# Extra warm-up matmuls on the tensor engine in the early steps of the first attention's batch pipeline

A Trainium2 kernel in raw Bass, reviewed for correctness before it was run.

## The reference

~~~python
import numpy as np
import jax
import jax.numpy as jnp
def _softmax(x, axis=-1):
    return jax.nn.softmax(x, axis=axis)
def _gelu(x):
    return jax.nn.gelu(x, approximate=True)
def _silu(x):
    return jax.nn.silu(x)
def _sigmoid(x):
    return jax.nn.sigmoid(x)
def _layernorm(x, axis=-1, eps=1e-05):
    m = jnp.mean(x, axis=axis, keepdims=True)
    v = jnp.var(x, axis=axis, keepdims=True)
    return (x - m) / jnp.sqrt(v + eps)
def _scatter_add(tgt, idx, src, axis=0):
    return tgt.at[idx].add(src)
def _segment_sum(src, seg, n):
    return jax.ops.segment_sum(src, seg, n)
kernel_name = 'mk_xattn_ffn_d2_seqx_r4_0da4d4'
def setup_inputs(seed: int=0):
    np.random.seed(seed)
    _w = jnp.asarray
    def _rec_inputs():
        import jax
        import jax.numpy as jnp
        _rk = jax.random.key(seed)
        x = -0.0002928 + 1 * jax.random.normal(jax.random.fold_in(_rk, 1), (16, 112, 256), jnp.float32)
        _lenS = 112 - jax.random.randint(jax.random.fold_in(_rk, 7), (16,), 0, max(1, 112 // 4) + 1, jnp.int32)
        _lenS2 = 375 - jax.random.randint(jax.random.fold_in(_rk, 8), (16,), 0, max(1, 375 // 4) + 1, jnp.int32)
        _ctx_1024P = jax.random.normal(jax.random.fold_in(_rk, 11), (16, 16, 256), jnp.float32)
        _ctx_1024c = jax.random.dirichlet(jax.random.fold_in(_rk, 511), 0.3 * jnp.ones((16,), jnp.float32), (16, 375))
        _ctx_1024t = jnp.einsum('bsk,bkd->bsd', _ctx_1024c, _ctx_1024P)
        _ctx_1024t = _ctx_1024t * jax.lax.rsqrt(jnp.mean(jnp.square(_ctx_1024t)) + 1e-12) * 0.953939
        ctx_1024 = 1.43633e-05 + 1.0001 * (_ctx_1024t + 0.3 * jax.random.normal(jax.random.fold_in(_rk, 611), (16, 375, 256), jnp.float32))
        return (x, ctx_1024)
    x, ctx_1024 = _rec_inputs()
    def _L0_xattn_setup():
        import jax, jax.numpy as jnp
        import numpy as np
        D, H = (256, 16)
        DH = D // H
        def _split_heads(z):
            b, t, _ = z.shape
            return z.reshape(b, t, H, DH).transpose(0, 2, 1, 3)
        key = jax.random.key(seed)
        ks = jax.random.split(key, 11)
        b, t, ta = (2, 512, 375)
        s = 1.0 / np.sqrt(D)
        return {'x': jax.random.normal(ks[0], (b, t, D), dtype=jnp.float32), 'xa': jax.random.normal(ks[1], (b, ta, D), dtype=jnp.float32), 'Wqkv': jax.random.normal(ks[2], (D, 3 * D), dtype=jnp.float32) * s, 'bqkv': jax.random.normal(ks[3], (3 * D,), dtype=jnp.float32) * 0.01, 'Wqkv_aux': jax.random.normal(ks[4], (D, 3 * D), dtype=jnp.float32) * s, 'bqkv_aux': jax.random.normal(ks[5], (3 * D,), dtype=jnp.float32) * 0.01, 'Wo': jax.random.normal(ks[6], (D, D), dtype=jnp.float32) * s, 'bo': jax.random.normal(ks[7], (D,), dtype=jnp.float32) * 0.01, 'g': jnp.zeros((H,), dtype=jnp.float32)}
    _L0_xattn_all = _L0_xattn_setup()
    _L0_xattn_in = {k: v for k, v in _L0_xattn_all.items() if k in ('Wqkv', 'bqkv', 'Wqkv_aux', 'bqkv_aux', 'Wo', 'bo', 'g')}
    del _L0_xattn_all
    def _L0_ffn_setup():
        import jax, jax.numpy as jnp
        import numpy as np
        B, S, D, F, E = (2, 256, 256, 512, 8)
        key = jax.random.key(seed)
        ks = jax.random.split(key, 6)
        scale = 0.02
        return {'x': jax.random.normal(ks[0], (B, S, D), dtype=jnp.float32), 'W1': jax.random.normal(ks[1], (E, D, F), dtype=jnp.float32) * scale, 'b1': jnp.zeros((E, F), dtype=jnp.float32), 'W2': jax.random.normal(ks[2], (E, F, D), dtype=jnp.float32) * scale, 'b2': jnp.zeros((E, D), dtype=jnp.float32), 'Wr': jax.random.normal(ks[3], (D, E), dtype=jnp.float32) * scale, 'br': jnp.zeros((E,), dtype=jnp.float32)}
    _L0_ffn_all = _L0_ffn_setup()
    _L0_ffn_in = {k: v for k, v in _L0_ffn_all.items() if k in ('W1', 'b1', 'W2', 'b2', 'Wr', 'br')}
    del _L0_ffn_all
    def _L1_xattn_setup():
        import jax, jax.numpy as jnp
        import numpy as np
        D_MODEL = 256
        B, S = (4, 512)
        key = jax.random.key(seed)
        ks = jax.random.split(key, 10)
        s = 1.0 / np.sqrt(D_MODEL)
        return {'k': jax.random.normal(ks[0], (B, S, D_MODEL), jnp.float32), 'v': jax.random.normal(ks[1], (B, S, D_MODEL), jnp.float32), 'q': jax.random.normal(ks[2], (B, S, D_MODEL), jnp.float32), 'Wk': jax.random.normal(ks[3], (D_MODEL, D_MODEL), jnp.float32) * s, 'Wv': jax.random.normal(ks[4], (D_MODEL, D_MODEL), jnp.float32) * s, 'bv': jnp.zeros((D_MODEL,), jnp.float32), 'Wq': jax.random.normal(ks[5], (D_MODEL, D_MODEL), jnp.float32) * s, 'bq': jnp.zeros((D_MODEL,), jnp.float32), 'Wo': jax.random.normal(ks[6], (D_MODEL, D_MODEL), jnp.float32) * s, 'bo': jnp.zeros((D_MODEL,), jnp.float32)}
    _L1_xattn_all = _L1_xattn_setup()
    _L1_xattn_in = {k: v for k, v in _L1_xattn_all.items() if k in ('Wk', 'Wv', 'bv', 'Wq', 'bq', 'Wo', 'bo')}
    del _L1_xattn_all
    def _L1_ffn_setup():
        import jax, jax.numpy as jnp
        import numpy as np
        key = jax.random.key(seed)
        k1, k2, k3, k4 = jax.random.split(key, 4)
        B, T, M = (4, 512, 256)
        E, F = (16, 1024)
        x = jax.random.normal(k1, (B, T, M), dtype=jnp.float32) * 0.02
        Wg = jax.random.normal(k2, (M, E), dtype=jnp.float32) * 0.02
        w1 = jax.random.normal(k3, (E, M, F), dtype=jnp.float32) * 0.02
        w2 = jax.random.normal(k4, (E, F, M), dtype=jnp.float32) * 0.02
        return {'x': x, 'Wg': Wg, 'w1': w1, 'w2': w2}
    _L1_ffn_all = _L1_ffn_setup()
    _L1_ffn_in = {k: v for k, v in _L1_ffn_all.items() if k in ('Wg', 'w1', 'w2')}
    del _L1_ffn_all
    return {'x': x, 'ctx_1024': ctx_1024, 'L0_xattn_Wqkv': _L0_xattn_in['Wqkv'], 'L0_xattn_bqkv': _L0_xattn_in['bqkv'], 'L0_xattn_Wqkv_aux': _L0_xattn_in['Wqkv_aux'], 'L0_xattn_bqkv_aux': _L0_xattn_in['bqkv_aux'], 'L0_xattn_Wo': _L0_xattn_in['Wo'], 'L0_xattn_bo': _L0_xattn_in['bo'], 'L0_xattn_g': _L0_xattn_in['g'], 'L0_ffn_W1': _L0_ffn_in['W1'], 'L0_ffn_b1': _L0_ffn_in['b1'], 'L0_ffn_W2': _L0_ffn_in['W2'], 'L0_ffn_b2': _L0_ffn_in['b2'], 'L0_ffn_Wr': _L0_ffn_in['Wr'], 'L0_ffn_br': _L0_ffn_in['br'], 'L1_xattn_Wk': _L1_xattn_in['Wk'], 'L1_xattn_Wv': _L1_xattn_in['Wv'], 'L1_xattn_bv': _L1_xattn_in['bv'], 'L1_xattn_Wq': _L1_xattn_in['Wq'], 'L1_xattn_bq': _L1_xattn_in['bq'], 'L1_xattn_Wo': _L1_xattn_in['Wo'], 'L1_xattn_bo': _L1_xattn_in['bo'], 'L1_ffn_Wg': _L1_ffn_in['Wg'], 'L1_ffn_w1': _L1_ffn_in['w1'], 'L1_ffn_w2': _L1_ffn_in['w2']}
def reference(x, ctx_1024, L0_xattn_Wqkv, L0_xattn_bqkv, L0_xattn_Wqkv_aux, L0_xattn_bqkv_aux, L0_xattn_Wo, L0_xattn_bo, L0_xattn_g, L0_ffn_W1, L0_ffn_b1, L0_ffn_W2, L0_ffn_b2, L0_ffn_Wr, L0_ffn_br, L1_xattn_Wk, L1_xattn_Wv, L1_xattn_bv, L1_xattn_Wq, L1_xattn_bq, L1_xattn_Wo, L1_xattn_bo, L1_ffn_Wg, L1_ffn_w1, L1_ffn_w2):
    import jax
    import jax.numpy as jnp
    def _L0_xattn_ref(x, xa, Wqkv, bqkv, Wqkv_aux, bqkv_aux, Wo, bo, g):
        import jax, jax.numpy as jnp
        import numpy as np
        D, H = (256, 16)
        DH = D // H
        def _split_heads(z):
            b, t, _ = z.shape
            return z.reshape(b, t, H, DH).transpose(0, 2, 1, 3)
        qkv = x @ Wqkv + bqkv
        qkv_a = xa @ Wqkv_aux + bqkv_aux
        q, k, v = (_split_heads(c) for c in jnp.split(qkv, 3, axis=-1))
        qa, ka, va = (_split_heads(c) for c in jnp.split(qkv_a, 3, axis=-1))
        scale = 1.0 / jnp.sqrt(jnp.float32(DH))
        dots = jnp.einsum('bhqd,bhkd->bhqk', q, k) * scale
        dots_aux = jnp.einsum('bhqd,bhkd->bhqk', q, ka) * scale
        p = jax.nn.softmax(dots, axis=-1)
        pa = jax.nn.softmax(dots_aux, axis=-1)
        h_main = jnp.einsum('bhqk,bhkd->bhqd', p, v)
        h_aux = jnp.einsum('bhqk,bhkd->bhqd', pa, va)
        gate = jax.nn.sigmoid(g).reshape(1, H, 1, 1)
        out = h_main * (1.0 - gate) + h_aux * gate
        b, _, t, _ = out.shape
        out = out.transpose(0, 2, 1, 3).reshape(b, t, H * DH)
        return out @ Wo + bo
    def _L0_ffn_ref(x, W1, b1, W2, b2, Wr, br):
        import jax, jax.numpy as jnp
        import numpy as np
        B, S, D, F, E = (2, 256, 256, 512, 8)
        router_logits = jnp.einsum('bsd,de->bse', x, Wr) + br
        expert_idx = jnp.argmax(router_logits, axis=-1)
        h = jax.nn.relu(jnp.einsum('bsd,edf->ebsf', x, W1) + b1[:, None, None, :])
        y = jnp.einsum('ebsf,efd->ebsd', h, W2) + b2[:, None, None, :]
        onehot = jax.nn.one_hot(expert_idx, E, dtype=x.dtype)
        out = jnp.einsum('ebsd,bse->bsd', y, onehot)
        return out
    def _L1_xattn_ref(k, v, q, Wk, Wv, bv, Wq, bq, Wo, bo):
        import jax, jax.numpy as jnp
        import numpy as np
        D_MODEL = 256
        B, S = (4, 512)
        kp = jnp.einsum('bsd,ed->bse', k, Wk)
        vp = jnp.einsum('bsd,ed->bse', v, Wv) + bv
        qp = jnp.einsum('bsd,ed->bse', q, Wq) + bq
        scale = 1.0 / jnp.sqrt(jnp.float32(kp.shape[-1]))
        scores = jnp.einsum('bqd,bkd->bqk', qp, kp) * scale
        probs = jax.nn.softmax(scores, axis=-1)
        ctx = jnp.einsum('bqk,bkd->bqd', probs, vp)
        return jnp.einsum('bqd,ed->bqe', ctx, Wo) + bo
    def _L1_ffn_ref(x, Wg, w1, w2):
        import jax, jax.numpy as jnp
        import numpy as np
        d = x.shape[-1]
        xr = x.reshape(-1, d)
        S = xr.shape[0]
        E = Wg.shape[1]
        C = (S + E - 1) // E
        gate = jax.nn.softmax(xr @ Wg, axis=-1)
        idx = jnp.argmax(gate, axis=1)
        gates_s = jnp.take_along_axis(gate, idx[:, None], axis=1)[:, 0]
        onehot = jax.nn.one_hot(idx, E, dtype=jnp.int32)
        loc = jnp.sum((jnp.cumsum(onehot, axis=0) - 1) * onehot, axis=1)
        valid = loc < C
        loc_pad = jnp.minimum(loc, C)
        dispatched = jnp.zeros((E, C + 1, d), dtype=x.dtype).at[idx, loc_pad].set(xr)
        dispatched = dispatched[:, :C]
        h = jax.nn.relu(jnp.einsum('ecm,emf->ecf', dispatched, w1))
        expert_out = jnp.einsum('ecf,efm->ecm', h, w2)
        gathered = expert_out[idx, jnp.minimum(loc, C - 1)]
        combined = gathered * (gates_s * valid.astype(x.dtype))[:, None]
        return combined.reshape(x.shape)
    x = x + _L0_xattn_ref(_layernorm(x, axis=-1), ctx_1024, L0_xattn_Wqkv, L0_xattn_bqkv, L0_xattn_Wqkv_aux, L0_xattn_bqkv_aux, L0_xattn_Wo, L0_xattn_bo, L0_xattn_g)
    x = x + _L0_ffn_ref(_layernorm(x, axis=-1), L0_ffn_W1, L0_ffn_b1, L0_ffn_W2, L0_ffn_b2, L0_ffn_Wr, L0_ffn_br)
    x = x + _L1_xattn_ref(ctx_1024, ctx_1024, _layernorm(x, axis=-1), L1_xattn_Wk, L1_xattn_Wv, L1_xattn_bv, L1_xattn_Wq, L1_xattn_bq, L1_xattn_Wo, L1_xattn_bo)
    x = x + _L1_ffn_ref(_layernorm(x, axis=-1), L1_ffn_Wg, L1_ffn_w1, L1_ffn_w2)
    return x
_drawn_inputs = setup_inputs
def setup_inputs(seed=0):
    import zlib
    import numpy as np
    out = dict(_drawn_inputs(seed))
    spreads = {'L0_xattn_g': (0.0, 0.355),
     'L0_ffn_b1': (0.0, 0.298),
     'L0_ffn_b2': (0.0, 0.1),
     'L0_ffn_br': (0.0, 0.1),
     'L1_xattn_bv': (0.0, 0.1),
     'L1_xattn_bq': (0.0, 0.441),
     'L1_xattn_bo': (0.0, 0.1)}
    factors = {'L0_xattn_bqkv': 7.708,
     'L0_xattn_bqkv_aux': 6.291,
     'L0_xattn_bo': 3.888,
     'L1_ffn_Wg': 4.809,
     'L1_ffn_w1': 5.647,
     'L1_ffn_w2': 4.684}
    for name, (base, spread) in spreads.items():
        noise = np.random.default_rng([zlib.crc32(name.encode()), seed]).standard_normal(out[name].shape)
        drawn = base * np.exp(spread * noise) if base else spread * noise
        out[name] = jnp.asarray(drawn.astype(out[name].dtype))
    for name, factor in factors.items():
        out[name] = (out[name] * factor).astype(out[name].dtype)
    return out
~~~

## The kernel before

This version passed the check below.

Parts that the change does not touch are left out, as marked.

~~~python
import math
from contextlib import ExitStack
import concourse.bass as bass
from concourse import mybir
F32 = mybir.dt.float32
BF16 = mybir.dt.bfloat16
I32 = mybir.dt.int32
ALU = mybir.AluOpType
ACT = mybir.ActivationFunctionType
AX = mybir.AxisListType.X
B, T, D = 16, 112, 256
S = 375
H, DH = 16, 16
KC, NC = 125, 3
CHUNKS = ((0, 128), (128, 128), (256, S - 256))
KV = S + T
EPS = 1e-5
TERMS_Q = (0, 0, 1, 0, 2, 1)
TERMS_K = (0, 1, 0, 2, 0, 1)
NT = len(TERMS_Q)
QK = NT * DH
ROWS = QK + 6
HG = 4
P = 128
E0, F0 = 8, 512
ROW_TILES = B * T // P
TILES = ROW_TILES + E0 - 1
E1, F1 = 16, 1024
C1 = (B * T) // E1
N = B * T
REGION = N + P
ROW0 = D + 1
ROW1 = 2 * D + 2
K_WORDS = H * KV // 2
STACK = K_WORDS + H * T // 2
FIRST = 6
FEW = 5
RING = 2 * F1
assert RING == F1 // P * D
CLEAR_FROM = 4
LATE = B - 3
PROBS = 8
# ... lines 43 to 88 left out
def program(nc, a, out):
    with ExitStack() as ctx:
        g = Shared()
        g.nc = nc
        def sb(name, shape, dt=F32, where=ctx):
            return where.enter_context(nc.sbuf_tensor(name, shape, dt))
        def sem(name):
            handle = nc.alloc_semaphore(name=name)
# ... lines 97 to 100 left out
        def dram(name, shape, dt=F32):
            return nc.dram_tensor(name, shape, dt, kind="Internal").ap()
        def keep_busy(to, times):
            for _ in range(times):
                nc.tensor.matmul(to[:, 0:P], g.ident[:, :], g.ident[:, :], start=True, stop=True)
        g.sb, g.sem, g.dram, g.keep_busy = sb, sem, dram, keep_busy
        g.psum = ctx.enter_context(nc.psum_tensor("psum", [P, 8, 512], F32))
        g.bank = [g.psum[:, k, :] for k in range(8)]
# ... lines 109 to 169 left out
def attention0(nc, a, g_):
    sem, dram, psum, bank, xs, ident, ident16 = g_.sem, g_.dram, g_.psum, g_.bank, g_.xs, g_.ident, g_.ident16
    neg_half, eps = g_.neg_half, g_.eps
    with ExitStack() as phase:
# ... lines 174 to 237 left out
        PAD = P + 2 * T
# ... lines 239 to 656 left out
                            constant()
                        dve.wait_ge(s["scored"], n.count(8, k + 1))
                        if k == 0 and (n - 1).real():
                            dve.wait_ge(s["msplit"], n.count(4))
                        pair, h = side(n) + 2 - 2 * (k % 2), 2 * k
                        nc.vector.tensor_reduce(neg_max[:, 0, h:h + 2], psum[0:T, pair:pair + 2, 0:S], AX, ALU.max, negate=True)
                        nc.vector.tensor_reduce(neg_max[:, 1, h:h + 2], psum[0:T, pair:pair + 2, S:KV], AX, ALU.max, negate=True).then_inc(s["max_done"], 1)
                    if (b - 4).real() and not (b - 2).real():
                        if k == 1 and b.c != B + 3:
                            r.stats(dve, b - 4, xs, s["x1_ready"])
                        if k == 5:
                            r.norm(dve, b - 4, xs)
                if (b - 2).real():
                    n = b - 2
                    dve.wait_ge(s["max_done"], n.count(8, 8))
                    if (n - 1).real():
                        dve.wait_ge(s["mt_mm"], n.count())
                    nc.vector.tensor_copy(max_parts[:, :, 0, :], neg_max[:, :, :]).then_inc(s["msplit"], 1)
                    dve.wait_ge(s["msplit"], n.count(4, 1))
                    nc.vector.tensor_tensor(max_rest[:, :, :], neg_max[:, :, :], max_parts[:, :, 0, :], ALU.subtract).then_inc(s["msplit"], 1)
                    dve.wait_ge(s["msplit"], n.count(4, 2))
                    nc.vector.tensor_copy(max_parts[:, :, 1, :], max_rest[:, :, :]).then_inc(s["msplit"], 1)
                    dve.wait_ge(s["msplit"], n.count(4, 3))
                    nc.vector.tensor_tensor(max_parts[:, :, 2, :], max_rest[:, :, :], max_parts[:, :, 1, :], ALU.subtract).then_inc(s["msplit"], 1)
                if (b - 4).real() and (b - 2).real():
                    r.stats(dve, b - 4, xs, s["x1_ready"])
                if (b - 3).real():
                    normalise(b - 3, 0)
                    if b.c == B + 1:
                        r.norm(dve, b - 4, xs)
                    normalise(b - 3, 1)
                if (b - 4).real() and (b - 2).real() and b.c != B + 1:
                    r.norm(dve, b - 4, xs)
                if (b + 1).real() and b.c != 2:
                    ln(b + 1)
                if b.c == 1:
                    gates()
                if (b - 4).real():
                    r.choose(dve, b - 4, r.bias[:, :])
                if b.real():
                    if (b - 1).real():
                        dve.wait_ge(s["low_done"], b.count(2))
                    dve.wait_ge(s["high_done"], b.count(6, 1))
                    rest_k(b, 1)
                if (b - 4).real() and b.c != B + 2:
                    r.place_rows(dve, b - 4)
                    r.place_done(b - 4)
                if b.real():
                    dve.wait_ge(s["high_done"], b.count(6, 5))
                    rest_qk(b)
                    dve.wait_ge(s["high_done"], b.count(6, 6))
                    rest_k(b, 0)
                if b.c == 2:
                    ln(b + 1)
                if b.c == 0:
                    dve.wait_ge(s["rest_done"], 6)
                    dve.wait_ge(s["mid_done"], 1)
                    nc.vector.tensor_copy(k_parts[0][:, 1, :, :], k_rest[:, :, :]).then_inc(s["mid_done"], 1)
                    dve.wait_ge(s["mid_done"], 2)
                    dve.wait_ge(s["low_done"], 1)
                    nc.vector.tensor_tensor(k_parts[0][:, 2, :, :], k_rest[:, :, :], k_parts[0][:, 1, :, :], ALU.subtract).then_inc(s["low_done"], 1)
                    limit()
                if (b - 3).real():
                    n = b - 3
                    dve.wait_ge(s["wo_mm"], n.count(1, 1))
                    dve.wait_ge(s["xc_ready"], n.count(1, 1))
                    row = xs[:, n.at(), :].rearrange("t o d -> t (o d)")
                    nc.vector.tensor_tensor(row, bank[1][0:T, 0:D], row, ALU.add).then_inc(s["x1_ready"], 1)
                if b.c == B + 2:
                    r.stats(dve, b - 3, xs, s["x1_ready"])
                    r.place_rows(dve, b - 4)
                    r.place_done(b - 4)
                    dve.wait_ge(s["b1_mm"], 1)
                    nc.vector.tensor_copy(g_.b1[:, :, :], bank[0][:, 0:E0 * (F0 // P)].rearrange("p (e f) -> p e f", e=E0)).then_inc(s["b1_made"], 1)
                if b.c == B + 1:
                    dve.wait_ge(s["table_made"], 4)
                    dve.wait_ge(s["totals"], 1)
                    nc.vector.tensor_tensor(nexts_i[:, :], bank[2][0:1, 0:E0], table["regions"], ALU.add).then_inc(s["nexts_ready"], 1)
                if b.c == B + 3:
                    lay_out()
            unrolled_steps(dve, step)
        @block.tensor
        def _(pe):
            pe.wait_ge(s["consts"], 6)
            g_.keep_busy(bank[6], 12)
            def turn_bias():
                pe.wait_ge(s["bias_made"], 1)
                for h in range(2):
                    last = nc.tensor.transpose(bank[7][:, 3 * h:3 * h + 3], bias_turned[:, h, :], ident[0:3, 0:3])
                last.then_inc(s["bias_mm"], 1)
            def turn_constants():
                pe.wait_ge(s["bv_mix"], 1)
                for h in range(2):
                    last = nc.tensor.transpose(bank[3][:, h * T:(h + 1) * T], bv_mix[:, h * P:(h + 1) * P], ident[0:T, 0:T])
                last.then_inc(s["bv_mm"], 1)
            def constant_row():
                pe.wait_ge(s["bv_t"], 1)
                pe.wait_ge(s["o_loaded"], 32)
                for h in range(2):
                    last = nc.tensor.matmul(bank[3][0:T, 0:D], bv_t[:, h, :], wo[:, h, :], start=(h == 0), stop=(h == 1))
                last.then_inc(s["c_mm"], 1)
            def turn(n, u):
                pe.wait_ge(s["pv_out"], n.count(2, u + 1))
                for g in range(2):
                    for o in range(2):
                        k = 2 * g + o
                        last = nc.tensor.transpose(bank[6 + u][0:T, k * P:(k + 1) * P], pv[u][:, g, o, :], ident[:, :])
                last.then_inc(s["turned_mm"], 1)
            def turn_back(n, u):
                pe.wait_ge(s["mixed_made"], n.count(2, u + 1))
                nc.tensor.transpose(bank[6 + u][:, 0:T], mixed_rows[:, u, :], ident[0:T, 0:T]).then_inc(s["mixed_mm"], 1)
            def max_scores(n, k):
                if k == 0:
                    pe.wait_ge(s_stack[n.third], n.turn(192, 192, 3))
                    if (n + 1).real():
                        pe.wait_ge(s["rest_done"], n.count(6, 11))
                if k == 1:
                    if (n + 1).real():
                        pe.wait_ge(s["rest_done"], n.count(6, 12))
                    pe.wait_ge(s["v_ready"], n.count(3, 3))
                    if (n - 2).real():
                        pe.wait_ge(s["x1_ready"], (n - 2).count(1, 1))
                if k >= 2:
                    pe.wait_ge(s["max_done"], n.count(8, k - 1))
                for j in range(2):
                    h = 2 * k + j
                    rows = min(P, (H - h) * T)
                    last = nc.tensor.matmul(bank[side(n) + 2 - 2 * (k % 2) + j][0:rows, 0:KV], q_flat[n.third][0:QK, h * T:h * T + rows],
                                            k_stack[n.third][0:QK, h, :], start=True, stop=True)
                last.then_inc(s["scored"], 1)
            def logits(n, k):
                g, c = k // 4, k % 4
                if k < 2 and (n - 2).real():
                    if k == 0:
                        pe.wait_ge(*r.logits_read(n - 2))
                    elif (n - 2).c < LATE:
                        pe.wait_ge(*r.counts_read(n - 2))
                deep = 3 if n.c == B - 1 else 2
                if k >= deep:
                    pe.wait_ge(s["exp_done"], n.count(16, k - deep + 1))
                lo, keys = (S, T) if c == 0 else CHUNKS[c - 1]
                for j in range(4):
                    h = 4 * g + j
                    first = h * KV + lo
                    wide = min(P, H * KV - first)
                    last = nc.tensor.matmul(key_bank(n, k)[0:wide, j * T:(j + 1) * T], k_flat[n.third][:, first:first + wide],
                                            q_stack[n.third][:, h, :], start=True, stop=True)
                last.then_inc(s["logits_mm"], 1)
            def values(n, k):
                g, c = k // 4, k % 4
                pe.wait_ge(s["exp_done"], n.count(16, k + 1))
                if k in (0, 8) and (n - 1).real():
                    pe.wait_ge(s["mixed_ready"], (n - 1).count(2, k // 8 + 1))
                keys, chunk, o = (T, 3, 0) if c == 0 else (CHUNKS[c - 1][1], c - 1, 1)
                for j in range(4):
                    h = 4 * g + j
                    col = (2 * (g % 2) + o) * T
                    last = nc.tensor.matmul(bank[6 + g // 2][32 * j:32 * j + 32, col:col + T], v[n.parity][0:keys, chunk, h, :],
                                            probs[k % PROBS][0:keys, j, :], start=(c <= 1), stop=(c == 0 or c == 3))
                last.then_inc(s["pv_done"], 1)
            def total(n):
                pe.wait_ge(r.s["placing"], n.count(3, 1))
                to = bank[7 if n.c == B - 1 else 2]
                nc.tensor.matmul(to[0:1, 0:E0], r.ones[:, 0:1], g_.acc[1 - n.parity][:, :], start=True, stop=True).then_inc(s["totals"], 1)
            def turn_context(b, h):
                for c, (lo, keys) in enumerate(CHUNKS):
                    last = nc.tensor.transpose(bank[home(b) + 1 + h][:, lo:lo + keys], ctx_in[b.parity][0:keys, c, h * P:(h + 1) * P],
                                               ident[0:keys, 0:keys])
                return last
            def keys_of(b, h):
                for a_ in range(2):
                    last = nc.tensor.matmul(bank[home(b) + (0, 3)[h]][:, 0:S], w_p[:, a_, 2, h, :], ct[b.parity][:, a_, :],
                                            start=(a_ == 0), stop=(a_ == 1))
                last.then_inc(s[f"ka{h}_mm"], 1)
            def first_logits(n):
                if n.c == 0:
                    pe.wait_ge(s["sides_ready"], 16)
                if n.c == 1:
                    pe.wait_ge(s["others_ready"], 32)
                pe.wait_ge(s_mr[n.parity], n.turn(16, 16))
                logits(n, 0)
                logits(n, 1)
            def slots(b):
                n, ahead = b - 3, b - 2
                def keys(first, end):
                    if n.real():
                        for k in range(first, end):
                            logits(n, k)
                def maxima(first, end):
                    if ahead.real():
                        for k in range(first, end):
                            max_scores(ahead, k)
                def sums(first, end):
                    if n.real():
                        for k in range(first, end):
                            values(n, k)
                if n.c == B - 2:
                    first_logits(n)
                if n.c == 0:
                    maxima(0, 2)
                    pe.wait_ge(s["inv_gate_ready"], 9)
                    first_logits(n)
                if n.c == B - 1:
                    keys(2, 4)
                    total(b - 5)
                    for k in range(0, 12, 2):
                        sums(k, k + 2)
                        keys(k + 4, k + 6)
                    sums(12, 16)
                    return
                for half in range(2):
                    l, m, v_ = 2 + 7 * half, 4 * half, 7 * half
                    keys(l, l + 1)
                    if n.c > 0 or half:
                        maxima(m, m + 1)
                    keys(l + 1, l + 2)
                    if n.c > 0 or half:
                        maxima(m + 1, m + 2)
                    keys(l + 2, l + 3)
                    sums(v_, v_ + 3)
                    keys(l + 3, l + 5)
                    maxima(m + 2, m + 4)
                    keys(l + 5, l + 7)
                    sums(v_ + 3, v_ + 7)
                sums(14, 16)
            def values_of(n, c):
                to = 4 if n.c == 0 else 0
                for h in range(2):
                    if c < 2:
                        last = nc.tensor.matmul(bank[to][:, c * D:(c + 1) * D], ct[n.parity][:, h, c * P:(c + 1) * P],
                                                w_aux[:, h, D:2 * D], start=(h == 0), stop=(h == 1))
                    elif c == 2:
                        last = nc.tensor.matmul(bank[to + 1][0:CHUNKS[2][1], 0:D], ct[n.parity][:, h, 2 * P:S], w_aux[:, h, D:2 * D],
                                                start=(h == 0), stop=(h == 1))
                    else:
                        last = nc.tensor.matmul(bank[to + 1][0:T, D:2 * D], xt[n.parity][:, h, :], w_x[:, h, 2 * D:3 * D],
                                                start=(h == 0), stop=(h == 1))
                if c % 2 == 1:
                    last.then_inc(s["v01_mm" if c == 1 else "v23_mm"], 1)
            def queries_of(b, h):
                for o in range(2):
                    for a_ in range(2):
                        last = nc.tensor.matmul(bank[home(b) + 2][:, (2 * h + o) * T:(2 * h + o + 1) * T], w_p[:, a_, 1 - o, h, :],
                                                xt[b.parity][:, a_, :], start=(a_ == 0), stop=(a_ == 1))
                if h == 1:
                    last.then_inc(s["qk_mm"], 1)
            def turn_rows(b):
                for h in range(2):
                    last = nc.tensor.transpose(bank[home(b)][:, h * T:(h + 1) * T], xn[b.parity][:, h * P:(h + 1) * P], ident[0:T, 0:T])
                last.then_inc(s["xt_mm"], 1)
            def turn_maxima(n):
                pe.wait_ge(s["msplit"], n.count(4, 4))
                pe.wait_ge(s["max_done"], n.count(8, 8))
                nc.tensor.transpose(bank[side(n) + 3][0:QK, 256:256 + T // 2].bitcast(BF16), max_parts[:, :, :, :].rearrange("t s k h -> t (s k h)"),
                                    ident16[0:T, 0:T]).then_inc(s["mt_mm"], 1)
            def third_step(b):
                n, v_n = b - 2, b - 1
                pe.wait_ge(s["rest_done"], 6)
                pe.wait_ge(s_ctx[b.parity], b.turn(32, 32))
                turn_context(b, 1)
                pe.wait_ge(s["xn_ready"], b.count(1, 1))
                turn_rows(b)
                turn_context(b, 0).then_inc(s["ct_mm"], 1)
                turn_constants()
                max_scores(n, 0)
                max_scores(n, 1)
                pe.wait_ge(s["xt_ready"], b.count(1, 1))
                values_of(v_n, 0)
                values_of(v_n, 1)
                max_scores(n, 2)
                pe.wait_ge(s["ct_ready"], b.count(2, 1))
                values_of(v_n, 2)
                max_scores(n, 3)
                values_of(v_n, 3)
                max_scores(n, 4)
                constant_row()
                max_scores(n, 5)
                pe.wait_ge(s["c_ready"], 1)
                keys_of(b, 1)
                max_scores(n, 6)
                pe.wait_ge(s["ct_ready"], b.count(2, 2))
                queries_of(b, 0)
                max_scores(n, 7)
                queries_of(b, 1)
                pe.wait_ge(s["v_ready"], v_n.count(3, 1))
                keys_of(b, 0)
                turn_maxima(n)
                g_.keep_busy(bank[6], 5)
            def step(b):
                if b.c == 2:
                    third_step(b)
                    return
                slots(b)
                if b.real():
                    if (b - 2).real():
                        pe.wait_ge(s["max_done"], (b - 2).count(8, 7))
                    pe.wait_ge(s_ctx[b.parity], b.turn(32, 32))
                    turn_context(b, 1)
                if (b - 4).real() and not (b - 2).real():
                    r.turn(pe, b - 4, ident)
                if b.real():
                    pe.wait_ge(s["xn_ready"], b.count(1, 1))
                    if (b - 2).real():
                        pe.wait_ge(s["max_done"], (b - 2).count(8, 8))
                    turn_rows(b)
                    turn_context(b, 0).then_inc(s["ct_mm"], 1)
                    if b.c == 0:
                        turn_bias()
                        g_.keep_busy(bank[6], 3)
                if (b - 2).real():
                    turn_maxima(b - 2)
                if (b - 3).real():
                    turn(b - 3, 0)
                    turn(b - 3, 1)
                    if b.c == B + 2:
                        pe.wait_ge(s["nexts_ready"], 1)
                    if b.c > B:
                        g_.keep_busy(bank[2], 7 if b.c == B + 1 else 2)
                if (b - 1).real():
                    n = b - 1
                    if n.c == 0:
                        pe.wait_ge(s["wv_loaded"], 32)
                    if b.real():
                        pe.wait_ge(s["xt_ready"], b.count(1, 1))
                        pe.wait_ge(s["ct_ready"], b.count(2, 1))
                    else:
                        pe.wait_ge(s["max_done"], (b - 2).count(8, 8))
                    values_of(n, 0)
                    values_of(n, 1)
                    values_of(n, 2)
                    if (b - 4).real():
                        r.turn(pe, b - 4, ident)
                    values_of(n, 3)
                elif (b - 2).real():
                    r.turn(pe, b - 4, ident)
                if (b - 4).real():
                    r.score(pe, b - 4)
                if (b - 3).real():
                    turn_back(b - 3, 0)
                    if b.c > B:
                        g_.keep_busy(bank[2], 2)
                    turn_back(b - 3, 1)
                    if b.c == B + 1:
                        first_logits(b - 2)
                    if b.c > B + 1:
                        g_.keep_busy(bank[2], 2)
                if b.real():
                    pe.wait_ge(s["xt_ready"], b.count(1, 1))
                    pe.wait_ge(s["ct_ready"], b.count(2, 2))
                    if (b - 2).real():
                        pe.wait_ge(s["mt_ready"], (b - 2).count(1, 1))
                    if b.c == 0:
                        pe.wait_ge(s["w_made"], 2)
                    keys_of(b, 1)
                    if b.c == 0:
                        pe.wait_ge(s["w_made"], 6)
                    queries_of(b, 0)
                    if (b - 4).real():
                        r.count(pe, b - 4)
                    queries_of(b, 1)
                if b.real():
                    if (b - 1).real():
                        pe.wait_ge(s["v_ready"], (b - 1).count(3, 1))
                    keys_of(b, 0)
                if b.real() and (b - 2).real():
                    first_logits(b - 2)
                if (b - 3).real():
                    n = b - 3
                    if (b - 1).real():
                        pe.wait_ge(s["v_ready"], (b - 1).count(3, 3))
                    pe.wait_ge(s["mixed_ready"], n.count(2, 2))
                    for h in range(2):
                        last = nc.tensor.matmul(bank[1][0:T, 0:D], mixed[:, h, :], wo[:, h, :], start=(h == 0), stop=(h == 1))
                    last.then_inc(s["wo_mm"], 1)
                if (b - 4).real() and not b.real():
                    if b.c == B + 3:
                        g_.keep_busy(bank[6], 4)
                    if b.c == B + 1:
                        pe.wait_ge(s["mt_ready"], B)
                    r.count(pe, b - 4)
                    if b.c == B:
                        g_.keep_busy(bank[2], 4)
                    if b.c == B + 2:
                        pe.wait_ge(g_.s_b1, 16)
                        nc.tensor.transpose(bank[0][:, 0:E0 * (F0 // P)], g_.b1_rows[:, :], ident[0:E0 * (F0 // P), 0:E0 * (F0 // P)]).then_inc(s["b1_mm"], 1)
                        g_.keep_busy(bank[4], 8)
                    if b.c == B + 3:
                        total(b - 4)
                        g_.keep_busy(bank[4], 24)
            unrolled_steps(pe, step)
def batch_routing(nc, g, phase, experts, region, tag, scores, scored, counts, acc, expd=None, deep=2):
    def sb(name, shape, dt=F32):
        return g.sb(f"{tag}_{name}", shape, dt, phase)
    r = Shared()
    r.number = sb("number", [T, B])
    r.down = sb("down", [T, experts])
    r.before = sb("before", [T, T], BF16)
    r.ones = sb("ones", [T, T], BF16)
    r.logits = sb("logits", [T, experts])
    r.best = sb("best", [T, 1])
    r.cand = sb("cand", [T, experts])
    r.first = sb("first", [T, 1])
    r.onehot = sb("onehot", [T, experts], BF16)
    r.mine = sb("mine", [T, experts])
    r.over = sb("over", [T, 1])
    r.start = sb("start", [T, 1])
    r.place = sb("place", [T, 1])
    r.place_i = [sb(f"place_i{p}", [T, 1], I32) for p in range(deep)]
    def place(n):
        return n.parity if deep == 2 else n.quarter
    s = {n: g.sem(f"{tag}_{n}") for n in "made steps chosen started counted placed placing over pool_turns".split()}
    scattered = [g.sem(f"{tag}_scattered{p}") for p in range(deep)]
    r.s, r.scattered = s, scattered
    CHOICE, PLACING = 4, 3
    def constants(pool):
        nc.gpsimd.iota(r.number[:, :], [[T, B]], base=0, channel_multiplier=1,
                       allow_small_or_imprecise_dtypes=True).then_inc(s["made"], 1)
        nc.gpsimd.iota(r.down[:, :], [[-1, experts]], base=experts, channel_multiplier=0,
                       allow_small_or_imprecise_dtypes=True).then_inc(s["made"], 1)
        nc.gpsimd.memset(r.ones[:, :], 1.0).then_inc(s["made"], 1)
        nc.gpsimd.memset(r.before[:, :], 1.0).then_inc(s["made"], 1)
        pool.wait_ge(s["made"], 4)
        nc.gpsimd.affine_select(out=r.before[:, :], in_=r.before[:, :], compare_op=ALU.is_gt, fill=0.0, base=0,
                                pattern=[[1, T]], channel_multiplier=-1).then_inc(s["made"], 1)
        nc.gpsimd.memset(acc[0][:, :], 0.0).then_inc(s["made"], 1)
        pool.wait_ge(s["made"], 6)
    def choose_negated(dve, n):
        if not n.looped() and n.c == 0:
            dve.wait_ge(s["made"], 6)
        dve.wait_ge(scored, n.count(1, 1))
        if (n - 1).real():
            dve.wait_ge(expd, (n - 1).count(1, 1))
        nc.vector.tensor_reduce(r.best[:, :], scores(n), AX, ALU.min).then_inc(s["steps"], 1)
        dve.wait_ge(s["steps"], n.count(3, 1))
        nc.vector.scalar_tensor_tensor(out=r.cand[:, :], in0=scores(n), scalar=r.best[:, :], in1=r.down[:, :],
                                       op0=ALU.is_le, op1=ALU.mult).then_inc(s["steps"], 1)
        dve.wait_ge(s["steps"], n.count(3, 2))
        nc.vector.tensor_reduce(r.first[:, :], r.cand[:, :], AX, ALU.max).then_inc(s["steps"], 1)
        dve.wait_ge(s["steps"], n.count(3, 3))
        nc.vector.tensor_scalar(r.onehot[:, :], r.down[:, :], r.first[:, :], None, ALU.is_equal).then_inc(s["chosen"], 1)
        nc.vector.tensor_scalar(r.start[:, :], r.first[:, :], -float(region), float(experts * region), ALU.mult, ALU.add).then_inc(s["started"], 1)
    def choose(dve, n, bias):
        if not n.looped() and n.c == 0:
            dve.wait_ge(s["made"], 6)
        dve.wait_ge(scored, n.count(1, 1))
        nc.vector.tensor_tensor(r.logits[:, :], scores(n), bias, ALU.add).then_inc(s["steps"], 1)
        dve.wait_ge(s["steps"], n.count(CHOICE, 1))
        nc.vector.tensor_reduce(r.best[:, :], r.logits[:, :], AX, ALU.max).then_inc(s["steps"], 1)
        dve.wait_ge(s["steps"], n.count(CHOICE, 2))
        nc.vector.scalar_tensor_tensor(out=r.cand[:, :], in0=r.logits[:, :], scalar=r.best[:, :], in1=r.down[:, :],
                                       op0=ALU.is_ge, op1=ALU.mult).then_inc(s["steps"], 1)
        dve.wait_ge(s["steps"], n.count(CHOICE, 3))
        nc.vector.tensor_reduce(r.first[:, :], r.cand[:, :], AX, ALU.max).then_inc(s["steps"], 1)
        dve.wait_ge(s["steps"], n.count(CHOICE, 4))
        nc.vector.tensor_scalar(r.onehot[:, :], r.down[:, :], r.first[:, :], None, ALU.is_equal).then_inc(s["chosen"], 1)
        nc.vector.tensor_scalar(r.start[:, :], r.first[:, :], -float(region), float(experts * region), ALU.mult, ALU.add).then_inc(s["started"], 1)
    def count(pe, n):
        pe.wait_ge(s["chosen"], n.count(1, 1))
        if (n - 1).real():
            pe.wait_ge(s["placing"], (n - 1).count(PLACING, 2))
        nc.tensor.matmul(counts(n), r.before[:, :], r.onehot[:, :], start=True, stop=False)
        nc.tensor.matmul(counts(n), r.ones[:, :], acc[n.parity][:, :], start=False, stop=True).then_inc(s["counted"], 1)
    def place_rows(dve, n, limit=None):
        dve.wait_ge(s["counted"], n.count(1, 1))
        nc.vector.tensor_tensor(acc[1 - n.parity][:, :], acc[n.parity][:, :], r.onehot[:, :], ALU.add).then_inc(s["placing"], 1)
# ... lines 1122 to 1207 left out
def ffn0(nc, a, g):
    bank = g.bank
    K2 = F0 // P
    with ExitStack() as phase:
# ... lines 1212 to 1215 left out
        with ExitStack() as tiles:
# ... lines 1217 to 1233 left out
            with block:
# ... lines 1235 to 1349 left out
                def _(pe):
                    def transpose_in(j):
# ... lines 1352 to 1356 left out
                        last.then_inc(s["x_mm"], 1)
                    g.keep_busy(bank[7], 13)
                    transpose_in(Item(0, 0, TILES))
                    g.keep_busy(bank[7], 2)
                    pe.wait_ge(g.s_w2, 16 * E0)
                    def step(j):
# ... lines 1363 to 1412 left out
                    setup()
                    g.keep_busy(bank[0], 8)
def attention1(nc, a, out, g):
    bank, xs, ident = g.bank, g.xs, g.ident
    with ExitStack() as phase:
# ... lines 1418 to 1446 left out
        with block:
# ... lines 1448 to 1629 left out
            def _(pe):
# ... lines 1631 to 1637 left out
                def step(b):
                    if not b.looped() and b.c in (1, 2):
                        g.keep_busy(bank[7], 3)
                    if b.real():
                        pe.wait_ge(s["xn2"], b.count(1, 1))
# ... lines 1643 to 1680 left out
                    if (b - 3).real():
                        n = b - 3
                        if n.c == B - 1:
                            g.keep_busy(bank[0], 9)
                        pe.wait_ge(s["xn3"], n.count(1, 1))
                        if (n - 1).real():
# ... lines 1687 to 1700 left out
                    if (b - 4).real():
                        if b.real():
                            pe.wait_ge(s["q"], b.count(2, 2))
                        elif b.c == B + 3:
                            g.keep_busy(bank[0], 5)
                        r.count(pe, b - 4)
                    if (b - 3).real():
# ... lines 1708 to 1715 left out
                        last.then_inc(s["logits_mm"], 1)
                g.keep_busy(bank[0], 10)
                attention_steps(pe, step)
                g.keep_busy(bank[0], 22)
def load_w(nc, sp, a, g, e, which):
    k = e.quarter
# ... lines 1722 to 1727 left out
def ffn1(nc, a, out, g):
    bank = g.bank
    KF = F1 // P
# ... lines 1731 to 1734 left out
    with ExitStack() as experts:
# ... lines 1736 to 1741 left out
        with block:
# ... lines 1743 to 1822 left out
            def _(pe):
                def transpose_in(e):
# ... lines 1825 to 1829 left out
                    last.then_inc(s["x_mm"], 1)
                g.keep_busy(bank[0], 5)
                transpose_in(Item(0, 0, E1, 4))
                g.keep_busy(bank[0], 2)
                LEAD = 2
                def up(e, f):
# ... lines 1836 to 1867 left out
def kernel(**inputs):
# ... lines 1869 to 1873 left out
    for name, value in inputs.items():
        array = np.ascontiguousarray(value)
        arrays[f"in_{name}"] = array
        args[name] = nc.dram_tensor(f"in_{name}", array.shape, mybir.dt.from_np(array.dtype), kind="ExternalInput").ap()
    out = nc.dram_tensor("out", (B, T, D), F32, kind="ExternalOutput").ap()
# ... lines 1879 to 1881 left out
~~~

## The change

The change fills two stretches in the start-up of `attention0` where the tensor engine would wait, so that its clock stays at the full rate when the dense score matmuls begin. It adds nine identity matmuls into bank 7 in `third_step`, after the constants are turned and before the first score matmuls of batch 0. It adds three into bank 6 in the fourth step, before the wait on `inv_gate_ready`. The results are thrown away, since the real matmuls that later use those banks start with `start=True`.

~~~diff
--- before.py
+++ after.py
@@ -853,8 +853,9 @@
                 if n.c == B - 2:
                     first_logits(n)
                 if n.c == 0:
                     maxima(0, 2)
+                    g_.keep_busy(bank[6], 3)
                     pe.wait_ge(s["inv_gate_ready"], 9)
                     first_logits(n)
                 if n.c == B - 1:
                     keys(2, 4)
@@ -917,8 +918,9 @@
                 pe.wait_ge(s["xn_ready"], b.count(1, 1))
                 turn_rows(b)
                 turn_context(b, 0).then_inc(s["ct_mm"], 1)
                 turn_constants()
+                g_.keep_busy(bank[7], 9)
                 max_scores(n, 0)
                 max_scores(n, 1)
                 pe.wait_ge(s["xt_ready"], b.count(1, 1))
                 values_of(v_n, 0)
~~~

## The check

The check is the build for the chip, then a run in the instruction-level simulator with its race detector on. The run must end, and the outputs must be finite and agree with the reference within bounds. The ways it can end:

A. it passes
B. a data race: two accesses to the same memory (SBUF, PSUM or DRAM) that nothing orders, a PSUM bank conflict among them
C. a semaphore race: a wait that different increments can meet, or an increment or clear that is not ordered with a wait and can change what the wait sees
D. deadlock or hang: instructions wait on each other for ever, whether the build finds the cycle, the simulator stops, or the run times out
E. NaN or inf turns up in an output or on the way
F. wrong values: finite, but they differ from the reference by more than the check allows
G. a read of memory that was never written or still holds another tile's data, or an access out of bounds
H. the build refuses the kernel: no space, an operand or instruction that the hardware rules do not allow, or a check of the builder such as low-precision accumulation
I. the chip stops the program with an error

## The review, before the run

`keep_busy(to, times)` writes `to[:, 0:P]` on all 128 partitions. It has no wait and no increment, so no semaphore count moves and no wait can starve. The operand `g.ident` was ready long before. The only question is who still owns banks 6 and 7, and which wait proves that they are free.

**Bank map.** `home` and `side` are not shown, but the visible code fixes them.
- In step 0, `g_.keep_busy(bank[6], 3)` follows `turn_context(b, 1)`, which fills `home(0)+2`. So `home(0)` cannot be 4; it is 0.
- Step 1 turns batch 1's context with no wait on the readers of batch 0's banks, so `home(1)` is 4.
- `third_step` opens with `pe.wait_ge(s["rest_done"], 6)`, all of batch 0, so `home(2)` is 0 again.
- `third_step` mixes `values_of(v_n, …)` in banks 0 and 1 and the constants in bank 3 with `max_scores(n, …)`. So `side(0)` is 4.

**Bank 6, fourth step (b = 3).** The last scores there are `max_scores(0, 6)`. `turn_maxima` in step 2 waits for `max_done` at `n.count(8, 8)`, so the Vector engine has finished reading. The old code already ran `g_.keep_busy(bank[6], 5)` right after that. The maxima of batch 0 lie in bank 7, columns 256:312, so they are untouched. `maxima(0, 2)` for batch 1 uses banks 0 to 3. `values(0, 0)` enters bank 6 later on the same engine with `start=True`. Safe.

**Bank 7, third step (b = 2).** This place deserves the least trust.
- In step 1, `keys_of(1, 1)` writes `bank[home(b) + (0, 3)[h]][:, 0:S]`, which is bank 7, columns 0:375.
- Those keys are read to make the high part (`high_done`). The Vector engine then reads them in `rest_k(b, 1)`, after `dve.wait_ge(s["high_done"], b.count(6, 1))`.
- The wait that frees banks 6 and 7 is inside `max_scores(n, 0)`: `pe.wait_ge(s["rest_done"], n.count(6, 11))`, which is 11. Batch 0 gives counts 1 to 6 and batch 1 gives 7 to 12.
- The nine new matmuls stand before that call.

The waits that the tensor engine has passed by then in step 2 are:
- `rest_done` at 6, which covers batch 0 only.
- `s_ctx`, the load of batch 2's context.
- `xn_ready` for batch 2. The Vector engine runs `ln(b + 1)` in its step 1 before `rest_k(b, 1)`, so this does not cover the read.
- `bv_mix` at 1, inside `turn_constants`. Its producer is not shown. `gates()` is the natural place, and it too is called in step 1 before `rest_k(b, 1)`.

At the end of step 1 the tensor engine also waits for `v_ready` at 1, before `keys_of(1, 0)`. That concerns batch 0's values and does not show that batch 1's keys have been read.

So nothing visible orders the write of `bank[7][:, 0:128]` after the reads of columns 0:375. The bytes overlap, and the Trainium skill's PSUM page calls a tensor-engine write beside another engine's access to the same bank and quadrant a collision. A write that came early would also replace 128 of the 375 key columns by identity products. The race detector should report the missing order first. The change would be saved only if `bv_mix` were produced after batch 1's `rest_k(b, 1)`.

**Checked and safe.**
- The turned bias from step 0 in bank 7 precedes `keys_of(1, 1)`, which overwrote it in the old kernel too.
- `bank[3]` keeps the turned constants; the new matmuls do not touch it.
- Accumulation bits: `max_scores` and the first `values` use `start=True`, and no group is open in bank 7 at the insertion.
- Shapes: 128 by 128 fp32 into 128 columns fits one bank, as at every other call.
- No loop or semaphore count changes, so a deadlock is unlikely.

Chances: A 0.18, B 0.75, C 0.01, D 0.01, E 0.005, F 0.03, G 0.01, H 0.004, I 0.001.

Forecast: B

## The result

The version failed with a data race.

~~~text
PsumBankConflict: PSUM bank conflict (core 0): PE WRITE(psum) and the earlier DVE READ(psum) both use PSUM bank 7, partitions 0-31, and nothing orders them: the earlier instruction is DVE instruction #40 and engine PE is only synchronized with DVE instructions through #31. Two engines may not access one 2048-byte PSUM bank within the same 32-partition quadrant at the same time, reads included and whether or not their bytes overlap (here partitions 0-127 on DVE and 0-127 on PE): the bank is one single-ported RAM per partition and the hardware does not arbitrate. On trn2 the NEFF runs to completion and NRT reports TRAINIUM_NC_ERROR_TYPE_PSUM_COLLISION (NRT_EXEC_COMPLETED_WITH_ERR, code 1004), a colliding read can return corrupted data and a colliding Activation or DVE write is mostly dropped; measured for every pairing of a PE write, an Activation read or write and a DVE read or write in one block, clean across quadrants and across banks. Order the two with a semaphore wait, or put them on different banks. (neuron-cc's scheduler fences such pairs, in a pass concourse does not run; Tile serializes the accesses to each PSUM bank.)
Prior Instruction I-2562 : DVE TensorScalarPtr wait:S[high_done]>=7 out=[dt.float32@rings_set+10621:[[16384, 128], [1, 375]]] in=[dt.float32@psum_set+3584:[[4096, 128], [1, 375]], dt.float32@bias_t_set+5:[[6, 128], [1, 1]], dt.bfloat16@rings_set+17833:[[32768, 128], [1, 375]]] op0=AluOpType.add reverse0=False op1=AluOpType.subtract reverse1=False apply_transpose=False is_tensor_scalar_addr=False is_scalar_tensor_tensor=True is_tensor_tensor_scan=False negate_second_output=False  update:S[rest_done]++1
Current Instruction I-4258 :  PE Matmult out=[dt.float32@psum_set+3584:[[4096, 128], [1, 128]]] in=[dt.float32@ident_set:[[128, 128], [1, 128]], dt.float32@ident_set:[[128, 128], [1, 128]]] start_tensor_calc=True stop_tensor_calc=True tile_size=(128, 128) tile_position=(0, 0) 
~~~

## The repair

A later version passed the same check. Against the failing version:

~~~diff
--- before.py
+++ after.py
@@ -912,20 +912,20 @@
                                     ident16[0:T, 0:T]).then_inc(s["mt_mm"], 1)
             def third_step(b):
                 n, v_n = b - 2, b - 1
                 pe.wait_ge(s["rest_done"], 6)
                 pe.wait_ge(s_ctx[b.parity], b.turn(32, 32))
                 turn_context(b, 1)
                 pe.wait_ge(s["xn_ready"], b.count(1, 1))
                 turn_rows(b)
                 turn_context(b, 0).then_inc(s["ct_mm"], 1)
+                g_.keep_busy(bank[3], 9)
                 turn_constants()
-                g_.keep_busy(bank[7], 9)
                 max_scores(n, 0)
                 max_scores(n, 1)
                 pe.wait_ge(s["xt_ready"], b.count(1, 1))
                 values_of(v_n, 0)
                 values_of(v_n, 1)
                 max_scores(n, 2)
                 pe.wait_ge(s["ct_ready"], b.count(2, 1))
                 values_of(v_n, 2)
                 max_scores(n, 3)
~~~

## Why

**The fault.** The line `g_.keep_busy(bank[7], 9)` in `third_step` writes bank 7 before the tensor engine has waited for the Vector engine's last read of that bank.

The message places both sides.
- The PE write starts at `psum_set+3584`. A bank holds 512 fp32 values, and 3584 / 512 = 7, so it is bank 7. It has 128 columns and takes `ident` for both operands, which is one matmul of `keep_busy`.
- The DVE read is at the same offset and takes 375 columns. It waits for `S[high_done]>=7` and adds one to `rest_done`.
- That wait is `dve.wait_ge(s["high_done"], b.count(6, 1))` at b = 1, since 6 × 1 + 1 = 7. The reader is therefore `rest_k(1, 1)`, which takes the remainder of batch 1's keys.
- Those keys were put there by `keys_of(1, 1)`, through `bank[home(b) + (0, 3)[h]][:, 0:S]`. With bank 7 and h = 1, `home(1)` is 4.

**What the tensor engine had waited for.** In `third_step` (b = 2) it passes `rest_done` at 6, `s_ctx`, `xn_ready` for batch 2, and `bv_mix` inside `turn_constants`.
- `rest_done` rises by six per batch, so 6 covers batch 0 only.
- On the Vector engine, `ln(b + 1)` in step 1 stands before `rest_k(b, 1)`, so `xn_ready` does not cover the read either.
- The producer of `bv_mix` is left out, but the message settles its effect. The PE is synchronised with DVE instructions through #31, and the reader is #40.

The wait that does cover the read is `pe.wait_ge(s["rest_done"], n.count(6, 11))` in `max_scores(n, 0)`, a value of 11. Before the change, `max_scores(0, 0)` was the first writer of banks 6 and 7 in this step, and it ran that wait first. The new line put a writer of bank 7 one call too early.

**The repair.** It takes out the line on bank 7 and puts `g_.keep_busy(bank[3], 9)` before `turn_constants()`.
- Both halves matter. The bank change removes the conflict. The earlier place keeps the fillers from overwriting the turned constants, which `turn_constants` puts in columns 0:224 of bank 3.
- Bank 3 is free at that point. With `home(0)` = 0 it last held `keys_of(0, 1)`. The Vector engine's remainder of those keys is one of batch 0's six `rest_done` increments, and `third_step` opens with `pe.wait_ge(s["rest_done"], 6)`.
- Batch 2's own turns go to banks 0, 1 and 2, so they do not meet bank 3.
- The transposes then overwrite columns 0:128 on the same engine.

This is a cure, not a silenced check. The write now follows an existing wait on the completion of the read, and no semaphore or count was changed to get it.

The other added line, `g_.keep_busy(bank[6], 3)` in the fourth step, is in the failing version and in the passing one. It has nothing to do with the fault.

Another repair would keep bank 7 and put `pe.wait_ge(s["rest_done"], 11)` before the fillers (not run). The fillers would then start only after that wait, so they could not fill any stall spent on it.

**Not settled.** Nothing shown gives the times of the two accesses, so it is open whether on a chip they would overlap, or which of them would come first. The simulator stopped at this pair. Which semaphore gave the synchronisation through #31 is not shown.

## On a chip

It could do real harm: by the PSUM page of the Trainium skill, a tensor-engine write that meets a Vector-engine read in one bank and quadrant raises `PSUM_COLLISION` (status 1004), and the read can return wrong data. Even without a meeting in time, an early write would replace 128 of the 375 key columns by identity products before `rest_k` reads them, which follows from the code. Whether the timing on a chip brings either about is not shown.

## The review in hindsight

The review named the fault and its letter. The deciding step was to find the wait that frees bank 7, `pe.wait_ge(s["rest_done"], n.count(6, 11))` inside `max_scores(n, 0)`, and to note: "The nine new matmuls stand before that call."

It then listed every wait passed since batch 1's keys were written and counted `rest_done` at 6 as batch 0 only. It worked out `home(1)` = 4 from visible code. The tool's `psum_set+3584`, 375 columns and `S[high_done]>=7` confirm the bank, the reader and the trip.

It left one escape open, the hidden producer of `bv_mix`, and said so. The message closes it: synchronisation reached DVE #31, and the read is #40.

One small step rested on names alone in the printed code: that the keys are also read "to make the high part (`high_done`)". The forecast did not need it. Passing the three fillers on bank 6 was right, since the repaired version keeps them.

## What to carry to other kernels

A filler matmul is a PSUM write like any other. Before adding one, name the last access to its bank by each other engine and the wait already passed that covers it. When such a line stands just before a call, look for the call's own waits inside it, because the bank may be freed only there. If no wait in front covers the bank, move the filler to a bank whose readers an earlier wait already covers, and place it before anything whose result it would overwrite. Check too that no accumulation group is open in that bank, because the filler's `start=True` would break it.
